# Softmax normalisation and output-projection stage regrouped into pairs of units with a longer lag, plus related changes to buffers, statistics order and slot schedule

A Trainium2 kernel in raw Bass, reviewed for correctness before it was run.

## The reference

~~~python
import numpy as np
import jax
import jax.numpy as jnp
def _softmax(x, axis=-1):
    return jax.nn.softmax(x, axis=axis)
def _gelu(x):
    return jax.nn.gelu(x, approximate=True)
def _silu(x):
    return jax.nn.silu(x)
def _sigmoid(x):
    return jax.nn.sigmoid(x)
def _layernorm(x, axis=-1, eps=1e-05):
    m = jnp.mean(x, axis=axis, keepdims=True)
    v = jnp.var(x, axis=axis, keepdims=True)
    return (x - m) / jnp.sqrt(v + eps)
def _scatter_add(tgt, idx, src, axis=0):
    return tgt.at[idx].add(src)
def _segment_sum(src, seg, n):
    return jax.ops.segment_sum(src, seg, n)
kernel_name = 'mk_flamingo_gated_d1_seqx_r8_8a0301'
def setup_inputs(seed: int=0):
    np.random.seed(seed)
    _w = jnp.asarray
    def _rec_inputs():
        import jax
        import jax.numpy as jnp
        _rk = jax.random.key(seed)
        x = -0.0002928 + 1 * jax.random.normal(jax.random.fold_in(_rk, 1), (128, 64, 128), jnp.float32)
        _lenS = 64 - jax.random.randint(jax.random.fold_in(_rk, 7), (128,), 0, max(1, 64 // 4) + 1, jnp.int32)
        _lenS2 = 64 - jax.random.randint(jax.random.fold_in(_rk, 8), (128,), 0, max(1, 64 // 4) + 1, jnp.int32)
        _ctx_1024P = jax.random.normal(jax.random.fold_in(_rk, 11), (128, 16, 128), jnp.float32)
        _ctx_1024c = jax.random.dirichlet(jax.random.fold_in(_rk, 511), 0.3 * jnp.ones((16,), jnp.float32), (128, 64))
        _ctx_1024t = jnp.einsum('bsk,bkd->bsd', _ctx_1024c, _ctx_1024P)
        _ctx_1024t = _ctx_1024t * jax.lax.rsqrt(jnp.mean(jnp.square(_ctx_1024t)) + 1e-12) * 0.953939
        ctx_1024 = -1.39393e-06 + 0.999914 * (_ctx_1024t + 0.3 * jax.random.normal(jax.random.fold_in(_rk, 611), (128, 64, 128), jnp.float32))
        _g = jax.random.normal(jax.random.fold_in(_rk, 9001), (2, 1), jnp.float32)
        _g = jnp.sign(_g) * jnp.maximum(jnp.abs(_g), 1.0) + (_g == 0) * 1.0
        g_xattn = _g[0]
        g_ffn = _g[1]
        return (x, ctx_1024, g_xattn, g_ffn)
    x, ctx_1024, g_xattn, g_ffn = _rec_inputs()
    def _L0_xattn_setup():
        import jax, jax.numpy as jnp
        import numpy as np
        D_MODEL = 128
        NUM_HEADS = 16
        D_K = D_MODEL // NUM_HEADS
        def _split_heads(x):
            B, S, _ = x.shape
            return x.reshape(B, S, NUM_HEADS, D_K).transpose(0, 2, 1, 3)
        key = jax.random.key(seed)
        ks = jax.random.split(key, 11)
        B, S = (2, 256)
        scale = 1.0 / np.sqrt(D_MODEL)
        inp = {'q': jax.random.normal(ks[0], (B, S, D_MODEL), jnp.float32), 'k': jax.random.normal(ks[1], (B, S, D_MODEL), jnp.float32), 'v': jax.random.normal(ks[2], (B, S, D_MODEL), jnp.float32), 'W_q': jax.random.normal(ks[3], (D_MODEL, D_MODEL), jnp.float32) * scale, 'b_q': jnp.zeros((D_MODEL,), jnp.float32), 'W_k': jax.random.normal(ks[4], (D_MODEL, D_MODEL), jnp.float32) * scale, 'b_k': jnp.zeros((D_MODEL,), jnp.float32), 'W_v': jax.random.normal(ks[5], (D_MODEL, D_MODEL), jnp.float32) * scale, 'b_v': jnp.zeros((D_MODEL,), jnp.float32), 'W_o': jax.random.normal(ks[6], (D_MODEL, D_MODEL), jnp.float32) * scale, 'b_o': jnp.zeros((D_MODEL,), jnp.float32)}
        return inp
    _L0_xattn_all = _L0_xattn_setup()
    _L0_xattn_in = {k: v for k, v in _L0_xattn_all.items() if k in ('W_q', 'b_q', 'W_k', 'b_k', 'W_v', 'b_v', 'W_o', 'b_o')}
    del _L0_xattn_all
    def _L0_ffn_setup():
        import jax, jax.numpy as jnp
        import numpy as np
        B, T, E, C, H, G = (2, 256, 8, 128, 256, 16)
        key = jax.random.key(seed)
        ks = jax.random.split(key, 7)
        return {'hidden_states': jax.random.normal(ks[0], (B, T, C), jnp.float32), 'w_red': jax.random.normal(ks[1], (C, G), jnp.float32) * 0.02, 'wg': jax.random.normal(ks[2], (E, G), jnp.float32), 'W1': jax.random.normal(ks[3], (E, C, H), jnp.float32) * 0.02, 'b1': jax.random.normal(ks[4], (E, H), jnp.float32) * 0.02, 'W2': jax.random.normal(ks[5], (E, H, C), jnp.float32) * 0.02, 'b2': jax.random.normal(ks[6], (E, C), jnp.float32) * 0.02}
    _L0_ffn_all = _L0_ffn_setup()
    _L0_ffn_in = {k: v for k, v in _L0_ffn_all.items() if k in ('w_red', 'wg', 'W1', 'b1', 'W2', 'b2')}
    del _L0_ffn_all
    return {'x': x, 'ctx_1024': ctx_1024, 'g_xattn': g_xattn, 'g_ffn': g_ffn, 'L0_xattn_W_q': _L0_xattn_in['W_q'], 'L0_xattn_b_q': _L0_xattn_in['b_q'], 'L0_xattn_W_k': _L0_xattn_in['W_k'], 'L0_xattn_b_k': _L0_xattn_in['b_k'], 'L0_xattn_W_v': _L0_xattn_in['W_v'], 'L0_xattn_b_v': _L0_xattn_in['b_v'], 'L0_xattn_W_o': _L0_xattn_in['W_o'], 'L0_xattn_b_o': _L0_xattn_in['b_o'], 'L0_ffn_w_red': _L0_ffn_in['w_red'], 'L0_ffn_wg': _L0_ffn_in['wg'], 'L0_ffn_W1': _L0_ffn_in['W1'], 'L0_ffn_b1': _L0_ffn_in['b1'], 'L0_ffn_W2': _L0_ffn_in['W2'], 'L0_ffn_b2': _L0_ffn_in['b2']}
def reference(x, ctx_1024, g_xattn, g_ffn, L0_xattn_W_q, L0_xattn_b_q, L0_xattn_W_k, L0_xattn_b_k, L0_xattn_W_v, L0_xattn_b_v, L0_xattn_W_o, L0_xattn_b_o, L0_ffn_w_red, L0_ffn_wg, L0_ffn_W1, L0_ffn_b1, L0_ffn_W2, L0_ffn_b2):
    import jax
    import jax.numpy as jnp
    def _L0_xattn_ref(q, k, v, W_q, b_q, W_k, b_k, W_v, b_v, W_o, b_o):
        import jax, jax.numpy as jnp
        import numpy as np
        D_MODEL = 128
        NUM_HEADS = 16
        D_K = D_MODEL // NUM_HEADS
        def _split_heads(x):
            B, S, _ = x.shape
            return x.reshape(B, S, NUM_HEADS, D_K).transpose(0, 2, 1, 3)
        qh = _split_heads(q @ W_q + b_q)
        kh = _split_heads(k @ W_k + b_k)
        vh = _split_heads(v @ W_v + b_v)
        scores = jnp.einsum('bhqd,bhkd->bhqk', qh, kh) / jnp.sqrt(jnp.asarray(D_K, qh.dtype))
        probs = jax.nn.softmax(scores, axis=-1)
        ctx = jnp.einsum('bhqk,bhkd->bhqd', probs, vh)
        B, H, S, Dk = ctx.shape
        out = ctx.transpose(0, 2, 1, 3).reshape(B, S, D_MODEL)
        return out @ W_o + b_o
    def _L0_ffn_ref(hidden_states, w_red, wg, W1, b1, W2, b2):
        import jax, jax.numpy as jnp
        import numpy as np
        B, T, E, C, H, G = (2, 256, 8, 128, 256, 16)
        b, t, c = hidden_states.shape
        x = hidden_states.reshape(-1, c)
        x_red = x @ w_red
        wg_n = wg / jnp.maximum(jnp.linalg.norm(wg, axis=1, keepdims=True), 0.0001)
        logits = x_red @ wg_n.T
        gates = jax.nn.softmax(logits, axis=1)
        scores = jnp.max(gates, axis=1)
        idx = jnp.argmax(gates, axis=1)
        h = jnp.einsum('nc,ech->neh', x, W1) + b1[None]
        h = jnp.take_along_axis(h, idx[:, None, None], axis=1)[:, 0, :]
        h = jax.nn.gelu(h, approximate=False)
        o = jnp.einsum('nh,ehc->nec', h, W2) + b2[None]
        o = jnp.take_along_axis(o, idx[:, None, None], axis=1)[:, 0, :]
        o = o * scores[:, None]
        return o.reshape(b, t, c)
    x = x + jnp.tanh(g_xattn[0]) * _L0_xattn_ref(_layernorm(x, axis=-1), ctx_1024, ctx_1024, L0_xattn_W_q, L0_xattn_b_q, L0_xattn_W_k, L0_xattn_b_k, L0_xattn_W_v, L0_xattn_b_v, L0_xattn_W_o, L0_xattn_b_o)
    x = x + jnp.tanh(g_ffn[0]) * _L0_ffn_ref(_layernorm(x, axis=-1), L0_ffn_w_red, L0_ffn_wg, L0_ffn_W1, L0_ffn_b1, L0_ffn_W2, L0_ffn_b2)
    return x
_drawn_inputs = setup_inputs
def setup_inputs(seed=0):
    import zlib
    import numpy as np
    out = dict(_drawn_inputs(seed))
    spreads = {'L0_xattn_b_q': (0.0, 0.447),
     'L0_xattn_b_k': (0.0, 0.8),
     'L0_xattn_b_v': (0.0, 0.1),
     'L0_xattn_b_o': (0.0, 0.1)}
    factors = {'L0_ffn_w_red': 8.0,
     'L0_ffn_wg': 8.0,
     'L0_ffn_W1': 8.0,
     'L0_ffn_b1': 8.0,
     'L0_ffn_W2': 8.0,
     'L0_ffn_b2': 8.0}
    for name, (base, spread) in spreads.items():
        noise = np.random.default_rng([zlib.crc32(name.encode()), seed]).standard_normal(out[name].shape)
        drawn = base * np.exp(spread * noise) if base else spread * noise
        out[name] = jnp.asarray(drawn.astype(out[name].dtype))
    for name, factor in factors.items():
        out[name] = (out[name] * factor).astype(out[name].dtype)
    return out
~~~

## The kernel before

This version passed the check below.

Parts that the change does not touch are left out, as marked.

~~~python
from contextlib import ExitStack
import concourse.bass as bass
from concourse import mybir
ALU = mybir.AluOpType
ACT = mybir.ActivationFunctionType
F32 = mybir.dt.float32
BF16 = mybir.dt.bfloat16
U32 = mybir.dt.uint32
I32 = mybir.dt.int32
AX_X = mybir.AxisListType.X
P = 128
D = 128
H = 16
DK = D // H
S = 64
B = 128
N = B * S
CU = 4
CT = CU * P
NC = N // CT
NU = N // P
RT = 4
HI = H // RT
EPS = 1e-5
ISC = float(DK) ** -0.5
NE = 8
GD = 16
HID = 256
HH = HID // P
NT = (N + NE * (P - 1)) // P
RW = D + 16
NX = NE + 1
DX = D + NX
R_MEAN, R_RSTD, R_GATE, R_ID = DX - 1, DX, DX + 1, DX + 2
ROWS = N + P
NB = 16
LAG1, LAG2, LAGV, LAGO = 4, 10, 11, 12
GROUPS = [(0, 12), (12, 24), (24, 36), (36, 44), (44, 52), (52, 56), (56, 60), (60, 64)]
LAST, LISTED = len(GROUPS) - 1, 3
EARLY = GROUPS[LISTED][1]
T1 = (EARLY * P - NE * (P - 1)) // P
T2 = NT - T1
SLOTS = NU + LAGO
def route_slots(g):
    r = GROUPS[g][1]
    if g <= LISTED:
        return r + 12, r + 13, r + 14, r + 17, r + 18, r + (19 if g < LISTED else 18)
    if g < LAST - 1:
        return r + 11, r + 12, r + 12, r + 13, r + 14, r + 14
    return r + 11, r + 11, r + 11, r + 12, r + 12, r + 13
def gated_block(nc, x, ctx_in, g_xattn, g_ffn, W_q, b_q, W_k, b_k, W_v, b_v, W_o, b_o, w_red, wg, W1, b1, W2, b2, out):
    es = ExitStack()
    with es:
        def sb(name, shape, dt=F32):
            return es.enter_context(nc.sbuf_tensor(name, shape, dt))
        def pb(name, shape, dt=F32):
            return es.enter_context(nc.psum_tensor(name, shape, dt))
        def sem(name):
            return es.enter_context(nc.semaphore(name))
# ... lines 60 to 62 left out
        records = nc.dram_tensor("records", [NE * ROWS + P, RW], F32, kind="Internal").ap()
        b2_parts = nc.dram_tensor("b2_parts", [3, NE * D], BF16, kind="Internal").ap()
# ... lines 65 to 82 left out
        mhalf = sb("mhalf", [P, CU])
        wred, wredT = sb("wred", [P, GD]), sb("wredT", [GD, P])
        wgs, wgn, wg2 = (sb(n, [NE, GD]) for n in ("wgs", "wgn", "wg2"))
        wgT = sb("wgT", [GD, NE])
        nrm = sb("nrm", [NE, 4])
        wmean = sb("wmean", [GD, 2])
        wc = sb("wc", [P, 32])
        w1 = sb("w1", [P, NE, HID])
        w2 = sb("w2", [P, NE, HH, D])
        w1l = sb("w1l", [P, NE, HID])
        bw = sb("bw", [P, 8])
        bhl = sb("bhl", [P, 3, 8], BF16)
        br = sb("br", [P, 2, 8])
        b2s = sb("b2s", [P, NE, D], BF16)
        pick = sb("pick", [P, P], BF16)
        tri, ones = sb("tri", [P, P], BF16), sb("ones", [P, P], BF16)
        XR = sb("XR", [P, NU, RW])
        X = XR[:, :, 0:D]
        XC = [sb(f"XC{i}", [P, CU, D]) for i in range(3)]
        C = [sb(f"C{i}", [P, CU, D]) for i in range(2)]
        st, mv = sb("st", [P, CU, 6]), [sb(f"mv{i}", [P, CU, 2]) for i in range(2)]
        ve, rstd = sb("ve", [P, CU]), sb("rstd", [P, CU])
        std = [sb(f"std{i}", [P, CU]) for i in range(3)]
        gsq = [sb(f"gsq{i}", [P, CU]) for i in range(2)]
        gve, dev2, bmean = sb("gve", [P, CU]), sb("dev2", [P, D]), sb("bmean", [P, 2])
        xn = sb("xn", [P, CU, D])
        xT = [sb(f"xT{i}", [P, CT]) for i in range(2)]
        cT, xwT = sb("cT", [P, CT]), sb("xwT", [P, P])
        Qf = sb("Qf", [P, CT])
        qb = [sb(f"qb{i}", [P, CT], BF16) for i in range(2)]
        kb = sb("kb", [P, CT], BF16)
        kT = [sb(f"kT{i}", [P, CU, 2, 2, S]) for i in range(3)]
        Kd = [sb(f"Kd{i}", [P, HI, CT], BF16) for i in range(2)]
        Qd = [sb(f"Qd{i}", [P, 2, CT]) for i in range(3)]
        V = [sb(f"V{i}", [P, CU, H, 32]) for i in range(3)]
        mx = [sb(f"mx{i}", [P, RT, P // RT]) for i in range(2)]
        mS = [sb(f"mS{i}", [P, P], BF16) for i in range(2)]
        MD = [sb(f"MD{i}", [P, 2, P], BF16) for i in range(2)]
        PT = [sb(f"PT{i}", [P, H, S]) for i in range(2)]
        TV = sb("TV", [P, 2 * CU, 32])
        rec = sb("rec", [P, 2 * CU, 2])
        NV = sb("NV", [P, 2 * CU, 2, DK])
        OT = [sb(f"OT{i}", [P, P]) for i in range(2)]
        rank, ebase = sb("rank", [P, NE]), sb("ebase", [P, NE])
        base = [sb(f"base{i}", [P, NE]) for i in range(len(GROUPS))]
        oh = sb("oh", [P, NU, NE], BF16)
        pos = sb("pos", [P, NU], U32)
        gn = max(b - a for a, b in GROUPS)
        ex, ey, ky = (sb(n, [P, gn, NE]) for n in ("ex", "ey", "ky"))
        col = sb("col", [P, 6, gn])
        blank = sb("blank", [P, RW])
        eid, row = sb("eid", [P, NT], I32), sb("row", [P, NT], I32)
        tile_i, tile_no = sb("tile_i", [P, T1], I32), sb("tile_no", [P, T1])
        cmpt = sb("cmpt", [P, T1, NE])
        rowf, rsum = sb("rowf", [P, T1]), sb("rsum", [P, T1])
        tl = sb("tl", [P, 10, NE])
        ti = sb("ti", [P, 2, NE], I32)
        edge = sb("edge", [P, NE + 1])
        bpos = sb("bpos", [P, NE], I32)
        rr = [sb(f"rr{i}", [P, RW]) for i in range(NB)]
        fo = [sb(f"fo{i}", [P, D]) for i in range(NB)]
        fx = [sb(f"fx{i}", [P, D]) for i in range(2)]
        fxT = [sb(f"fxT{i}", [P, P]) for i in range(2)]
        w1s = [sb(f"w1s{i}", [P, HID]) for i in range(2)]
        fgT = [sb(f"fgT{i}", [P, HH, P]) for i in range(2)]
        sc = pb("sc", [P, RT, 512])
        pv = pb("pv", [P, 512])
        m0, m1, m2 = (pb(n, [P, 512]) for n in ("m0", "m1", "m2"))
        x_in = [sem(f"x_in{i}") for i in range(3)]
        c_in = [sem(f"c_in{i}") for i in range(2)]
        qk_in, w_in = sem("qk_in"), sem("w_in")
        we_in, bp_out, bs_in, w1_in, w1_ok = (sem(n) for n in ("we_in", "bp_out", "bs_in", "w1_in", "w1_ok"))
        ident_ok, const_ok, zero_v, zero_p = sem("ident_ok"), sem("const_ok"), sem("zero_v"), sem("zero_p")
        pstep, one_ok = sem("pstep"), sem("one_ok")
        hsel_ok, vden_ok, perm_ok, brow_ok, bvb_ok, sel_ok = (sem(n) for n in ("hsel_ok", "vden_ok", "perm_ok", "brow_ok", "bvb_ok", "sel_ok"))
        bcol_ps, b16_ok, tg_ok, bvo_ps, tgbo_ok = (sem(n) for n in ("bcol_ps", "b16_ok", "tg_ok", "bvo_ps", "tgbo_ok"))
        nrm_ok, wgn_ok, wgn_ps, wsum_ok, wgT_ok, wc_ps, wc_ok = (
            sem(n) for n in ("nrm_ok", "wgn_ok", "wgn_ps", "wsum_ok", "wgT_ok", "wc_ps", "wc_ok"))
        bhl_ok = sem("bhl_ok")
        chain = sem("chain")
        st_ok, mv_ok, ve_ok, rstd_ok, xn_ok, xb_ok = (
            sem(n) for n in ("st_ok", "mv_ok", "ve_ok", "rstd_ok", "xn_ok", "xb_ok"))
        xT_ps, cT_ps, xT_sb, cT_sb = (sem(n) for n in ("xT_ps", "cT_ps", "xT_sb", "cT_sb"))
        q_ps, k_ps, v_ps = (sem(n) for n in ("q_ps", "k_ps", "v_ps"))
        qb_ok, qf_ok, kb_ok, kT_ok, v_ok = (sem(n) for n in ("qb_ok", "qf_ok", "kb_ok", "kT_ok", "v_ok"))
        kd_in = [sem(f"kd_in{i}") for i in range(2)]
        qd_in = [sem(f"qd_in{i}") for i in range(3)]
        md_ok = sem("md_ok")
        imask_ok, par_ok, bkp_ok = sem("imask_ok"), sem("par_ok"), sem("bkp_ok")
        s1_ps, mxa_ok, mx_ok, mT_ps, mS_ok, s2_ps, pt_ok = (sem(n) for n in ("s1_ps", "mxa_ok", "mx_ok", "mT_ps", "mS_ok", "s2_ps", "pt_ok"))
        pv_ps, tv_ok, rec_ok, nv_ok, ot_ok, x1_ok = (
# ... lines 174 to 186 left out
        NQK, NWI, NWE = 4, 9, 1 + NE
# ... lines 188 to 206 left out
        def _(sp):
            def load_x(c):
                sp.dma_start(XC[c % 3][:, :, :], x_t[:, CU * c:CU * c + CU]).then_inc(x_in[c % 3], 16)
            def load_c(c):
                sp.dma_start(C[c % 2][:, :, :], c_t[:, CU * c:CU * c + CU]).then_inc(c_in[c % 2], 16)
# ... lines 212 to 214 left out
            for p in range(2):
                sp.dma_start(wv[:, p, :].rearrange("k (h d) -> k h d", d=DK),
                             W_v.rearrange("k (h p d) -> p k h d", p=2, d=DK)[p]).then_inc(w_in, 16)
            sp.dma_start(wox[:, 0:D], W_o).then_inc(w_in, 16)
            sp.dma_start(gx[:, :], g_xattn.rearrange("(o n) -> o n", o=1).to_broadcast([P, 1])).then_inc(w_in, 16)
            sp.dma_start(gf[:, :], g_ffn.rearrange("(o n) -> o n", o=1).to_broadcast([P, 1])).then_inc(w_in, 16)
            sp.dma_start(bvc[:, :], b_v.rearrange("(n o) -> n o", o=1)).then_inc(w_in, 16)
            sp.dma_start(bo[:, :], b_o.rearrange("(o n) -> o n", o=1).to_broadcast([P, D])).then_inc(w_in, 16)
            sp.dma_start(wred[:, :], w_red).then_inc(w_in, 16)
            sp.dma_start(wgs[:, :], wg).then_inc(w_in, 16)
# ... lines 225 to 227 left out
            def weights(s):
                for e in range(2 * s - 2, 2 * s):
                    if 1 <= s < 5:
                        sp.dma_start(w1[:, e], W1[e]).then_inc(w1_in, 16)
                        sp.dma_start(w1l[:, e], W1[e, D - 1:D, :].to_broadcast([P, HID])).then_inc(w1_in, 16)
                for e in range(2 * s - 10, 2 * s - 8):
                    if 5 <= s < 9:
# ... lines 235 to 246 left out
            def next_loads(s):
# ... lines 248 to 250 left out
                if s + 3 < NC:
                    sp.wait_ge(xn_ok, s + 1)
                    sp.wait_ge(xb_ok, s + 1)
                    load_x(s + 3)
            for s in range(NC):
# ... lines 256 to 275 left out
            def record(i):
                q = i % NB
                if i >= NB:
                    sp.wait_ge(scat[q], 16 * (i // NB))
                if first_of_four(i):
                    row_of.update(zip(four(i), nc.values_load_multi_w_load_instructions(
                        row[0:1, four(i).start:four(i).stop], (mybir.EngineType.SP,), min_val=0, max_val=NE * ROWS,
                        skip_runtime_bounds_check_because="a count of rows, cut at the blank block's first")[1]))
                sp.dma_start(rr[q][:, :], records[bass.ds(row_of.pop(i), P), :]).then_inc(r_in[q], 16)
            sp.wait_ge(row_ok, 1)
            sp.wait_ge(rec_out, 16 * EARLY)
# ... lines 287 to 295 left out
            sp.wait_ge(blank_out, 16 * NE)
            sp.wait_ge(rec_late, 16 * (NU - EARLY))
            sp.wait_ge(row_ok, 2)
            for i in range(T1, NT):
                record(i)
            for q in range(NB):
                sp.wait_ge(scat[q], 16 * ((NT - 1 - q) // NB + 1))
        @block.gpsimd
        def _(pool):
            nc.gpsimd.memset(one[:, :], 1.0).then_inc(one_ok, 1)
            nc.gpsimd.memset(mhalf[:, :], -0.5)
            nc.gpsimd.memset(ident[:, :], 0.0).then_inc(pstep, 1)
            pool.wait_ge(pstep, 1)
            nc.gpsimd.affine_select(out=ident[:, :], in_=ident[:, :], compare_op=ALU.not_equal, fill=1.0, base=0,
                                    pattern=[[-1, P]], channel_multiplier=1).then_inc(ident_ok, 1)
            def deviation(c):
                pool.wait_ge(ve_ok, c + 1)
                nc.gpsimd.tensor_tensor(rstd[:, :], ve[:, :], mhalf[:, :], ALU.pow).then_inc(rstd_ok, 1)
                if c < 2:
                    nc.gpsimd.tensor_copy(XR[:, CU * c:CU * c + CU, R_MEAN], mv[c % 2][:, :, 0])
                else:
                    nc.gpsimd.tensor_scalar(XR[:, CU * c:CU * c + CU, R_MEAN], mv[c % 2][:, :, 0], bmean[:, 1:2], None, ALU.add)
                pool.wait_ge(rstd_ok, c + 1)
                if c >= 3:
                    pool.wait_ge(lgx_ok, c - 2)
                nc.gpsimd.tensor_tensor(std[c % 3][:, :], ve[:, :], rstd[:, :], ALU.mult).then_inc(std_ok, 1)
            def with_bias(c):
                if c < 2:
                    pool.wait_ge(std_ok, 2)
                    nc.gpsimd.tensor_scalar(XR[:, CU * c:CU * c + CU, R_MEAN], XR[:, CU * c:CU * c + CU, R_MEAN], bmean[:, 1:2], None,
                                            ALU.add)
                nc.gpsimd.tensor_tensor(X[:, CU * c:CU * c + CU, :], XC[c % 3][:, :, :],
                                        tgbo[:, :].rearrange("p (o d) -> p o d", o=1).to_broadcast([P, CU, D]),
                                        ALU.add).then_inc(xb_ok, 1)
            def norm(c):
                deviation(c)
                pool.wait_ge(xT_ps, c)
                for u in range(CU):
                    i = nc.gpsimd.tensor_scalar(xn[:, u, :], XC[c % 3][:, u, :], mv[c % 2][:, u, 0:1], rstd[:, u:u + 1],
                                                ALU.subtract, ALU.mult)
                i.then_inc(xn_ok, 1)
                with_bias(c)
            def gate_norm(c):
                pool.wait_ge(gsq_ok, CU * c + CU)
                if c >= 1:
                    pool.wait_ge(g_pay, c)
                nc.gpsimd.tensor_scalar(gve[:, :], gsq[c % 2][:, :], 1.0 / D, EPS, ALU.mult, ALU.add).then_inc(gve_ok, 1)
                pool.wait_ge(gve_ok, c + 1)
                nc.gpsimd.tensor_tensor(XR[:, CU * c:CU * c + CU, R_RSTD], gve[:, :], mhalf[:, :], ALU.pow).then_inc(g_pay, 1)
            def fold_bias(half):
                pool.wait_ge(w1_in, 16 * 2 * NE)
                r = slice(NE // 2 * half, NE // 2 * half + NE // 2)
                nc.gpsimd.tensor_tensor(w1[:, r, :], w1[:, r, :], w1l[:, r, :], ALU.subtract).then_inc(w1_ok, 1)
            def send(first, last):
                for u in range(first, last):
                    for g in range(len(GROUPS)):
                        if u == GROUPS[g][0]:
                            pool.wait_ge(pos_ok, g + 1)
                            pool.wait_ge(gate_ok, g + 1)
                    nc.gpsimd.indirect_dma_start(out=records, out_offset=bass.IndirectOffsetOnAxis(ap=pos[:, u:u + 1], axis=0),
                                                 in_=XR[:, u, :], in_offset=None).then_inc(rec_out if u < EARLY else rec_late, 16)
            nc.gpsimd.memset(V[0][:, :, :, :], 0.0).then_inc(zero_p, 1)
            nc.gpsimd.memset(V[1][:, :, :, :], 0.0).then_inc(zero_p, 1)
            deviation(0)
            deviation(1)
            pool.wait_ge(nrm_ok, 1)
            nc.gpsimd.tensor_tensor(nrm[:, 1:2], nrm[:, 0:1], nrm[:, 3:4], ALU.pow).then_inc(nrm_ok, 1)
            nc.gpsimd.memset(V[2][:, :, :, :], 0.0).then_inc(zero_p, 1)
            pool.wait_ge(tgbo_ok, 1)
            with_bias(0)
            with_bias(1)
            def constants():
# ... lines 368 to 376 left out
                nc.gpsimd.iota(tile_i[:, :], pattern=[[1, T1]], base=0, channel_multiplier=0)
                nc.gpsimd.iota(pos[:, :].bitcast(I32), pattern=[[P, NU]], base=0, channel_multiplier=1).then_inc(pstep, 1)
                pool.wait_ge(pstep, 2)
                nc.gpsimd.affine_select(out=tri[:, :], in_=tri[:, :], compare_op=ALU.is_gt, fill=0.0, base=0,
                                        pattern=[[1, P]], channel_multiplier=-1)
# ... lines 382 to 384 left out
                nc.gpsimd.memset(blank[:, R_ID:R_ID + 1].bitcast(I32), N).then_inc(const_ok, 1)
                pool.wait_ge(const_ok, 1)
                pool.dma_start(records[NE * ROWS:NE * ROWS + P, :], blank[:, :]).then_inc(fill_out, 16)
            def spread(c):
                pool.wait_ge(mS_ok, c + 1)
                if c == 0:
                    pool.wait_ge(imask_ok, 1)
                if c >= 2:
                    pool.wait_ge(s2_ps, CU * (c - 1))
                nc.gpsimd.tensor_tensor(MD[c % 2][:, :, :],
                                        mS[c % 2][:, :].rearrange("p (o t) -> p o t", o=1).to_broadcast([P, 2, P]),
                                        imask[:, :].rearrange("p (i o) -> p i o", o=1).to_broadcast([P, 2, P]),
                                        ALU.mult).then_inc(md_ok, 1)
            sent = 0
            for s in range(NC + 4):
# ... lines 400 to 412 left out
                send(sent + before, sent + before + behind)
                sent += before + behind
            for i in range(NT):
                q = i % NB
                if i == 6:
                    send(*GROUPS[LAST])
                pool.wait_ge(f_out, i + 1)
                nc.gpsimd.indirect_dma_start(
                    out=out_rows, out_offset=bass.IndirectOffsetOnAxis(ap=rr[q][:, R_ID:R_ID + 1].bitcast(U32), axis=0),
                    in_=fo[q][:, :], in_offset=None, bounds_check=N - 1, oob_is_err=False).then_inc(scat[q], 16)
        @block.scalar
        def _(act):
            act.dma_start(wk[:, :], W_k).then_inc(qk_in, 16)
            act.dma_start(wq[:, :], W_q).then_inc(qk_in, 16)
            for i, b_ in enumerate((b_q, b_k)):
                act.dma_start(brow[:, i, :], b_.rearrange("(o n) -> o n", o=1)).then_inc(qk_in, 16)
            act.wait_ge(one_ok, 1)
            nc.scalar.activation(warm[:, :], one[:, :], ACT.Copy)
            act.wait_ge(qk_in, 16 * NQK)
            def permuted(w, wp):
                nc.scalar.activation(wp[:, :].rearrange("p (t d i) -> p t d i", t=RT, d=DK),
                                     w[:, :].rearrange("p (t i d) -> p t d i", t=RT, d=DK), ACT.Copy).then_inc(perm_ok, 1)
            def permuted_biases():
                for i in range(2):
# ... lines 437 to 476 left out
            def turned_weights():
                act.wait_ge(wt_ps, 1)
                nc.scalar.activation(wt[:, :, :].rearrange("p a c -> p (a c)"), pv[:, P:3 * P], ACT.Copy).then_inc(wt_ok, 1)
            def output_logits():
                act.wait_ge(woc_ps, 1)
                nc.scalar.activation(clog[:, :], pv[:, NX:2 * NX], ACT.Copy)
                nc.scalar.activation(wox[:, D:DX], pv[:, 0:NX], ACT.Copy).then_inc(wox_ok, 1)
            def turned_context(s):
                act.wait_ge(cT_ps, s + 1)
                if s >= 1:
                    act.wait_ge(v_ps, s)
                nc.scalar.activation(cT[:, :], m1[:, :], ACT.Copy).then_inc(cT_sb, 1)
            def keys(s):
                act.wait_ge(k_ps, s + 1)
                if s >= 1:
                    act.wait_ge(kd_in[(s - 1) % 2], 16 * HI * ((s - 1) // 2 + 1))
                nc.scalar.activation(kb[:, :], m1[:, :], ACT.Identity, bias=b16[:, 1:2]).then_inc(kb_ok, 1)
            def keys_turned(s):
                if s >= 3:
# ... lines 496 to 511 left out
            for k in range(SLOTS):
                s, j = k // CU, k % CU
                n = k - LAG2
                if 0 <= n < NU:
                    act.wait_ge(s2_ps, n + 1)
                    act.wait_ge(mxa_ok, min(k - LAG1 + 1, NU))
                    if n >= 2:
                        act.wait_ge(pv_ps, pv_turn(n - 2 + LAGV))
                    pt = PT[n % 2][:, :, :].rearrange("p (t i) q -> p t (i q)", t=RT)
                    nc.scalar.activation(pt[:, 0:2], sc[:, 0:2, 256:512], ACT.Exp)
                    act.wait_ge(mx_ok, min(k - LAG1 + 1, NU))
                    nc.scalar.activation(pt[:, 2:4], sc[:, 2:4, 256:512], ACT.Exp).then_inc(pt_ok, 1)
                if k == 7:
# ... lines 525 to 531 left out
                if j == 0 and s < NC:
                    act.wait_ge(xT_ps, s + 1)
                    if s >= 2:
                        act.wait_ge(xw_ps, s - 1)
                    nc.scalar.activation(xT[s % 2][:, :], m0[:, :], ACT.Copy).then_inc(xT_sb, 1)
                if k == 0:
                    keys_turned(0)
# ... lines 539 to 546 left out
                if j == 2 and s < NC:
                    act.wait_ge(q_ps, s + 1)
                    if s >= 2:
                        act.wait_ge(s1_ps, CU * (s - 1))
                    nc.scalar.activation(qb[s % 2][:, :], m0[:, :], ACT.Identity, bias=b16[:, 0:1], scale=ISC).then_inc(qb_ok, 1)
                    if s >= 1:
                        act.wait_ge(qd_in[(s - 1) % 3], 16 * HI * ((s - 1) // 3 + 1))
                    nc.scalar.activation(Qf[:, :], m0[:, :], ACT.Identity, bias=b16[:, 0:1], scale=ISC).then_inc(qf_ok, 1)
                if j == 3 and s < NC:
                    act.wait_ge(v_ps, s + 1)
                    if s < 3:
                        act.wait_ge(zero_p, s + 1)
                    else:
                        act.wait_ge(pv_ps, pv_turn(CU * (s - 3) + CU - 1 + LAGV))
                    for p in range(2):
                        r = slice(S * p, S * p + S)
# ... lines 563 to 600 left out
        def _(dve):
# ... lines 602 to 694 left out
            def x_logits(c):
# ... lines 696 to 698 left out
                nc.vector.tensor_tensor(XR[:, CU * c:CU * c + CU, D:D + NE],
                                        m2[:, 2 * P:3 * P].rearrange("p (u r) -> p u r", u=CU)[:, :, 0:NE],
                                        std[c % 3][:, :].rearrange("p (u o) -> p u o", o=1).to_broadcast([P, CU, NE]),
                                        ALU.mult).then_inc(lgx_ok, 1)
            def split_biases():
                dve.wait_ge(we_in, 16)
# ... lines 705 to 720 left out
            def route_lead(g):
# ... lines 722 to 725 left out
                nc.vector.scalar_tensor_tensor(out=k_, in0=e_, scalar=0.0, in1=per_expert(rank[:, :], m), op0=ALU.is_equal,
                                               op1=ALU.mult).then_inc(lead_ok, 1)
            def route_pick(g):
                f, l = GROUPS[g]
# ... lines 730 to 734 left out
            def route_count(g, counts):
# ... lines 736 to 739 left out
                nc.vector.tensor_tensor(ky[:, 0:m, :], counts[:, 0:m * NE].rearrange("p (u e) -> p u e", e=NE),
                                        per_expert(start[:, :], m), ALU.add).then_inc(cnt_rd, 1)
            def route_place(g):
                f, l = GROUPS[g]
# ... lines 744 to 747 left out
                with nc.allow_low_precision("whole numbers"):
                    nc.vector.tensor_reduce(pos[:, f:l], k_, AX_X, ALU.add).then_inc(pos_ok, 1)
                dve.wait_ge(g_pay, l // CU)
                nc.vector.tensor_tensor(e_, e_, XR[:, f:l, R_RSTD:R_RSTD + 1].to_broadcast([P, m, NE]), ALU.mult).then_inc(diff_ok, 1)
            def route_gate(g):
                f, l = GROUPS[g]
# ... lines 754 to 762 left out
                link(nc.vector.reciprocal(c_[:, 4], c_[:, 3]))
                nc.vector.tensor_scalar(XR[:, f:l, R_GATE], c_[:, 4], tgf[:, 0:1], None, ALU.mult).then_inc(gate_ok, 1)
            def running(a, b):
                w = 1
# ... lines 767 to 830 left out
            def f_norm(i):
                q, p = i % NB, i % 2
                dve.wait_ge(r_in[q], 16 * (i // NB) + 16)
                if i >= 2:
                    dve.wait_ge(f_tr, i - 1)
                nc.vector.tensor_scalar(fx[p][:, 0:D - 1], rr[q][:, 0:D - 1], rr[q][:, R_MEAN:R_MEAN + 1], rr[q][:, R_RSTD:R_RSTD + 1],
                                        ALU.subtract, ALU.mult).then_inc(f_xn, 1)
            e_of = {}
            def f_weights(i):
# ... lines 840 to 850 left out
            for k in range(SLOTS):
# ... lines 852 to 856 left out
                    if c >= 2 and u == 0:
                        dve.wait_ge(mT_ps, c - 1)
                    for t, done in ((0, mxa_ok), (2, mx_ok)):
                        nc.vector.tensor_reduce(mx[c % 2][:, t:t + 2, HI * u:HI * u + HI],
                                                sc[:, t:t + 2, 0:256].rearrange("p t (i k) -> p t i k", i=HI),
                                                AX_X, ALU.max).then_inc(done, 1)
                n = k - LAGV
                if 0 <= n < NU:
                    dve.wait_ge(pv_ps, pv_turn(k))
                    nc.vector.transpose(TV[:, :, :].rearrange("p a r -> p (a r)"), pv[:, 0:2 * P]).then_inc(tv_ok, 1)
                n = k - LAGO
                if 0 <= n < NU:
                    dve.wait_ge(pv_ps, pv_turn(k))
                    dve.wait_ge(xb_ok, n // CU + 1)
                    dve.wait_ge(lgx_ok, n // CU + 1)
                    nc.vector.scalar_tensor_tensor(out=XR[:, n, 0:DX], in0=pv[:, 2 * P:2 * P + DX], scalar=tg[:, 0:1], in1=XR[:, n, 0:DX],
                                                   op0=ALU.mult, op1=ALU.add).then_inc(x1_ok, 1)
                n = k - LAGV
                if 0 <= n < NU:
                    dve.wait_ge(tv_ok, n + 1)
                    nc.vector.reciprocal(rec[:, :, :], TV[:, :, 2 * DK:2 * DK + 2]).then_inc(rec_ok, 1)
                if 2 * CU <= k + 6 < NU:
                    stat_sum(k + 6)
                if 0 <= n < NU:
                    dve.wait_ge(rec_ok, n + 1)
                    nc.vector.tensor_tensor(NV[:, :, :, :], TV[:, :, 0:2 * DK].rearrange("p a (l d) -> p a l d", l=2),
                                            rec[:, :, :].rearrange("p a (l o) -> p a l o", o=1).to_broadcast([P, 2 * CU, 2, DK]),
                                            ALU.mult).then_inc(nv_ok, 1)
                if 2 * CU <= k + 7 < NU:
                    stat(k + 7)
                if 0 <= n < NU:
                    dve.wait_ge(nv_ok, n + 1)
                    nc.vector.transpose(OT[n % 2][:, :], NV[:, :, :, :].rearrange("p a l d -> p (a l d)")).then_inc(ot_ok, 1)
                if j == 1 and 2 <= s < NC + 2:
                    x_logits(s - 2)
                if k == 1:
                    gate_weights()
                    make_masks()
                if k == 2:
                    bias_row()
                if 5 <= k < 7:
                    i = nc.vector.memset(Qd[2][:, k - 5, :], 0.0)
# ... lines 899 to 920 left out
                if k in (SLOTS - 4, SLOTS - 3):
                    f_weights(k - SLOTS + 4)
                if k >= SLOTS - 3:
                    f_norm(k - SLOTS + 3)
            def f_end(i):
                q = i % NB
                dve.wait_ge(f_o, i + 1)
                if i >= NB:
                    dve.wait_ge(scat[q], 16 * (i // NB))
                nc.vector.scalar_tensor_tensor(out=fo[q][:, :], in0=(m0, m1)[i % 2][:, 0:D], scalar=rr[q][:, R_GATE:R_GATE + 1],
                                               in1=rr[q][:, 0:D], op0=ALU.mult, op1=ALU.add).then_inc(f_out, 1)
            for k in range(2, NT + 2):
                if k == 6:
                    route_count(LAST, last_count)
                if k + 1 < NT:
                    f_norm(k + 1)
                if k == 2:
                    route_peak(LAST)
                    route_lead(LAST)
# ... lines 940 to 951 left out
        def _(pe):
# ... lines 953 to 958 left out
            def setup_out():
                pe.wait_ge(bvb_ok, 1)
                pe.wait_ge(b16_ok, 1)
                nc.tensor.matmul(m2[:, 128:128 + D], bvb[:, :], wox[:, 0:D], start=True, stop=True).then_inc(bvo_ps, 1)
            def setup_gate():
                pe.wait_ge(w_in, 16 * NWI)
                pe.wait_ge(tgbo_ok, 1)
                nc.tensor.transpose(m2[0:GD, 0:P], wred[:, :], ident[:, :])
                pe.wait_ge(wgn_ok, 1)
                nc.tensor.transpose(m2[0:GD, P:P + NE], wgn[:, :], ident[0:NE, 0:NE]).then_inc(wgn_ps, 1)
            def setup_turn():
                nc.tensor.transpose(pv[:, P:2 * P], wox[:, 0:D], ident[:, :])
                nc.tensor.transpose(pv[:, 2 * P:3 * P], tgbo[:, :], ident[:, :]).then_inc(wt_ps, 1)
            def setup_logits():
                pe.wait_ge(wt_ok, 1)
# ... lines 974 to 978 left out
            def setup_gate_end():
                pe.wait_ge(wgT_ok, 2)
                nc.tensor.matmul(m2[:, 0:NE], wredT[:, :], wgT[:, :], start=True, stop=True).then_inc(wc_ps, 1)
            def scores2(n):
                c, u = n // CU, n % CU
# ... lines 984 to 1015 left out
            def scores(k):
                n = k - LAG2
                if 0 <= n < NU:
# ... lines 1019 to 1026 left out
                    else:
                        pe.wait_ge(pt_ok, n)
                    pe.wait_ge(mx_ok, min(k - LAG1, NU))
                    scores2(n)
            def count(g, o):
# ... lines 1032 to 1041 left out
            def values(k):
# ... lines 1043 to 1046 left out
                if no >= 1:
                    pe.wait_ge(x1_ok, min(no, NU))
                last = None
                if 0 <= n < NU:
                    c, u = n // CU, n % CU
                    pe.wait_ge(pt_ok, n + 1)
                    if u == 0:
                        pe.wait_ge(v_ok, c + 1)
                    if n >= 1:
                        pe.wait_ge(tv_ok, n)
                    vf = V[c % 3][:, :, :, :].rearrange("p u h r -> p (u h r)")
                    for i in range(2):
                        for b in range(2):
                            for t in range(RT):
                                at = 32 * (H * u + 8 * b + 2 * t + i)
                                last = nc.tensor.matmul(
                                    pv[32 * t:32 * t + 32, P * b:P * b + P].rearrange("p (h i q) -> p i h q", h=2, i=2)[:, i],
                                    vf[:, at:at + 32], PT[n % 2][:, HI * t + 2 * b + i, :].rearrange("p (h q) -> p h q", h=2),
                                    start=True, stop=True, skip_group_check=True)
                if 0 <= no < NU:
                    pe.wait_ge(ot_ok, no + 1)
                    last = nc.tensor.matmul(pv[:, 2 * P:2 * P + DX], OT[no % 2][:, :], wox[:, :], start=True, stop=True,
                                            skip_group_check=True)
                if last is not None:
                    last.then_inc(pv_ps, 1)
            def x_logits(c):
                pe.wait_ge(xT_sb, c + 1)
                pe.wait_ge(wc_ok, 1)
                if c >= 1:
                    pe.wait_ge(lgx_ok, c)
                for u in range(CU):
                    i = nc.tensor.matmul(m2[32 * u:32 * u + 32, P:2 * P], wc[:, :], xT[c % 2][:, P * u:P * u + P],
# ... lines 1079 to 1087 left out
            def keys(s):
                pe.wait_ge(cT_sb, s + 1)
                if s == 0:
                    pe.wait_ge(perm_ok, 1)
                nc.tensor.matmul(m1[:, :], wkp[:, :], cT[:, :], start=True, stop=True).then_inc(k_ps, 1)
            def f_rows(k):
                pe.wait_ge(f_xn, k + 1)
                nc.tensor.transpose(sc[:, k % 2, 0:P], fx[k % 2][:, :], ident[:, :]).then_inc(f_tr, 1)
            def f_hidden(k):
                p = k % 2
# ... lines 1098 to 1105 left out
            for k in range(SLOTS):
                s, j = k // CU, k % CU
                scores(k)
                peaks(k)
                if k == SLOTS - 1:
                    f_hidden(0)
                    f_rows(1)
                values(k)
                if k == SLOTS - 2:
                    f_rows(0)
                if j == 3 and 1 <= s < NC + 1:
                    x_logits(s - 1)
                if j == 0 and s < NC:
                    if s == 0:
                        context(0)
                        keys(0)
                        setup_attention()
                    pe.wait_ge(xn_ok, s + 1)
                    if s >= 1:
                        pe.wait_ge(qf_ok, s)
# ... lines 1126 to 1130 left out
                if j == 0 and 2 <= s < NC + 2:
                    pe.wait_ge(xwT_ok, s - 1)
                    nc.tensor.transpose(m2[:, 2 * P:3 * P], xwT[:, :], ident[:, :]).then_inc(xwt_ps, 1)
                    pe.wait_ge(mx_ok, CU * (s - 1))
                    nc.tensor.transpose(m2[:, 0:P], mx[s % 2][:, :, :].rearrange("p t r -> p (t r)"),
# ... lines 1136 to 1138 left out
                if j == 2 and s < NC:
# ... lines 1140 to 1142 left out
                    if k - 1 in count_at:
                        pe.wait_ge(cnt_rd, count_at[k - 1] + 1)
                    nc.tensor.matmul(m0[:, :], wqp[:, :], xT[s % 2][:, :], start=True, stop=True).then_inc(q_ps, 1)
                if j == 3 and s < NC:
                    pe.wait_ge(kb_ok, s + 1)
# ... lines 1148 to 1165 left out
                if k in count_at:
                    pe.wait_ge(xT_sb, min(s + 1, NC))
                    pe.wait_ge(qf_ok, min(s, NC))
                    count(count_at[k], m0)
            pe.wait_ge(eid_ok, 1)
# ... lines 1171 to 1206 left out
_INS = ["x", "ctx_1024", "g_xattn", "g_ffn", "L0_xattn_W_q", "L0_xattn_b_q", "L0_xattn_W_k", "L0_xattn_b_k",
        "L0_xattn_W_v", "L0_xattn_b_v", "L0_xattn_W_o", "L0_xattn_b_o", "L0_ffn_w_red", "L0_ffn_wg",
        "L0_ffn_W1", "L0_ffn_b1", "L0_ffn_W2", "L0_ffn_b2"]
def kernel(**inputs):
# ... lines 1211 to 1216 left out
    for name in _INS:
        a = _np.ascontiguousarray(inputs[name])
        arrays[f"in_{name}"] = a
        args.append(nc.dram_tensor(f"in_{name}", a.shape, _mybir.dt.from_np(a.dtype), kind="ExternalInput").ap())
    args.append(nc.dram_tensor("out_0", (B, S, D), F32, kind="ExternalOutput").ap())
# ... lines 1222 to 1225 left out
~~~

## The change

The change cuts Vector-engine instruction count in the attention tail. Two units of transposed attention output are collected in `TV`, and one reciprocal, one multiply and one block transpose then serve both, with the output projection moved one slot later (`LAGO` 13). The reciprocals live in unused columns of the `pv` PSUM bank, `w1l` shares storage with the `fo` buffers, and layer-norm statistics run in pairs on the alternate slots. GpSimd adds a precomputed negative mean instead of subtracting, and the late routing slots and the logit matmul are moved to suit.

~~~diff
--- before.py
+++ after.py
@@ -33,9 +33,9 @@
 DX = D + NX
 R_MEAN, R_RSTD, R_GATE, R_ID = DX - 1, DX, DX + 1, DX + 2
 ROWS = N + P
 NB = 16
-LAG1, LAG2, LAGV, LAGO = 4, 10, 11, 12
+LAG1, LAG2, LAGV, LAGO = 4, 10, 11, 13
 GROUPS = [(0, 12), (12, 24), (24, 36), (36, 44), (44, 52), (52, 56), (56, 60), (60, 64)]
 LAST, LISTED = len(GROUPS) - 1, 3
 EARLY = GROUPS[LISTED][1]
 T1 = (EARLY * P - NE * (P - 1)) // P
@@ -45,10 +45,10 @@
     r = GROUPS[g][1]
     if g <= LISTED:
         return r + 12, r + 13, r + 14, r + 17, r + 18, r + (19 if g < LISTED else 18)
     if g < LAST - 1:
-        return r + 11, r + 12, r + 12, r + 13, r + 14, r + 14
-    return r + 11, r + 11, r + 11, r + 12, r + 12, r + 13
+        return r + 12, r + 13, r + 13, r + 14, r + 15, r + 15
+    return r + 12, r + 12, r + 12, r + 13, r + 13, r + 14
 def gated_block(nc, x, ctx_in, g_xattn, g_ffn, W_q, b_q, W_k, b_k, W_v, b_v, W_o, b_o, w_red, wg, W1, b1, W2, b2, out):
     es = ExitStack()
     with es:
         def sb(name, shape, dt=F32):
@@ -88,9 +88,8 @@
         wmean = sb("wmean", [GD, 2])
         wc = sb("wc", [P, 32])
         w1 = sb("w1", [P, NE, HID])
         w2 = sb("w2", [P, NE, HH, D])
-        w1l = sb("w1l", [P, NE, HID])
         bw = sb("bw", [P, 8])
         bhl = sb("bhl", [P, 3, 8], BF16)
         br = sb("br", [P, 2, 8])
         b2s = sb("b2s", [P, NE, D], BF16)
@@ -100,9 +99,9 @@
         X = XR[:, :, 0:D]
         XC = [sb(f"XC{i}", [P, CU, D]) for i in range(3)]
         C = [sb(f"C{i}", [P, CU, D]) for i in range(2)]
         st, mv = sb("st", [P, CU, 6]), [sb(f"mv{i}", [P, CU, 2]) for i in range(2)]
-        ve, rstd = sb("ve", [P, CU]), sb("rstd", [P, CU])
+        ve, rstd, nmean = sb("ve", [P, CU]), sb("rstd", [P, CU]), sb("nmean", [P, CU])
         std = [sb(f"std{i}", [P, CU]) for i in range(3)]
         gsq = [sb(f"gsq{i}", [P, CU]) for i in range(2)]
         gve, dev2, bmean = sb("gve", [P, CU]), sb("dev2", [P, D]), sb("bmean", [P, 2])
         xn = sb("xn", [P, CU, D])
@@ -118,12 +117,11 @@
         mx = [sb(f"mx{i}", [P, RT, P // RT]) for i in range(2)]
         mS = [sb(f"mS{i}", [P, P], BF16) for i in range(2)]
         MD = [sb(f"MD{i}", [P, 2, P], BF16) for i in range(2)]
         PT = [sb(f"PT{i}", [P, H, S]) for i in range(2)]
-        TV = sb("TV", [P, 2 * CU, 32])
-        rec = sb("rec", [P, 2 * CU, 2])
-        NV = sb("NV", [P, 2 * CU, 2, DK])
-        OT = [sb(f"OT{i}", [P, P]) for i in range(2)]
+        TV = sb("TV", [P, 2, 2 * CU, 32])
+        NV = sb("NV", [P, 2, 2 * CU, 2, DK])
+        OT = [sb(f"OT{i}", [P, 2, P]) for i in range(2)]
         rank, ebase = sb("rank", [P, NE]), sb("ebase", [P, NE])
         base = [sb(f"base{i}", [P, NE]) for i in range(len(GROUPS))]
         oh = sb("oh", [P, NU, NE], BF16)
         pos = sb("pos", [P, NU], U32)
@@ -139,15 +137,18 @@
         ti = sb("ti", [P, 2, NE], I32)
         edge = sb("edge", [P, NE + 1])
         bpos = sb("bpos", [P, NE], I32)
         rr = [sb(f"rr{i}", [P, RW]) for i in range(NB)]
-        fo = [sb(f"fo{i}", [P, D]) for i in range(NB)]
+        fo_all = sb("fo_all", [P, NB, D])
+        fo = [fo_all[:, i, :] for i in range(NB)]
+        w1l = fo_all[:, :, :].rearrange("p (e h) c -> p e (h c)", e=NE)
         fx = [sb(f"fx{i}", [P, D]) for i in range(2)]
         fxT = [sb(f"fxT{i}", [P, P]) for i in range(2)]
         w1s = [sb(f"w1s{i}", [P, HID]) for i in range(2)]
         fgT = [sb(f"fgT{i}", [P, HH, P]) for i in range(2)]
         sc = pb("sc", [P, RT, 512])
         pv = pb("pv", [P, 512])
+        rec = pv[:, 400:432].rearrange("p (b a l) -> p b a l", b=2, l=2)
         m0, m1, m2 = (pb(n, [P, 512]) for n in ("m0", "m1", "m2"))
         x_in = [sem(f"x_in{i}") for i in range(3)]
         c_in = [sem(f"c_in{i}") for i in range(2)]
         qk_in, w_in = sem("qk_in"), sem("w_in")
@@ -159,10 +160,10 @@
         nrm_ok, wgn_ok, wgn_ps, wsum_ok, wgT_ok, wc_ps, wc_ok = (
             sem(n) for n in ("nrm_ok", "wgn_ok", "wgn_ps", "wsum_ok", "wgT_ok", "wc_ps", "wc_ok"))
         bhl_ok = sem("bhl_ok")
         chain = sem("chain")
-        st_ok, mv_ok, ve_ok, rstd_ok, xn_ok, xb_ok = (
-            sem(n) for n in ("st_ok", "mv_ok", "ve_ok", "rstd_ok", "xn_ok", "xb_ok"))
+        st_ok, mv_ok, ve_ok, rstd_ok, nmean_ok, xn_ok, xb_ok = (
+            sem(n) for n in ("st_ok", "mv_ok", "ve_ok", "rstd_ok", "nmean_ok", "xn_ok", "xb_ok"))
         xT_ps, cT_ps, xT_sb, cT_sb = (sem(n) for n in ("xT_ps", "cT_ps", "xT_sb", "cT_sb"))
         q_ps, k_ps, v_ps = (sem(n) for n in ("q_ps", "k_ps", "v_ps"))
         qb_ok, qf_ok, kb_ok, kT_ok, v_ok = (sem(n) for n in ("qb_ok", "qf_ok", "kb_ok", "kT_ok", "v_ok"))
         kd_in = [sem(f"kd_in{i}") for i in range(2)]
@@ -314,8 +315,9 @@
                 if c < 2:
                     nc.gpsimd.tensor_copy(XR[:, CU * c:CU * c + CU, R_MEAN], mv[c % 2][:, :, 0])
                 else:
                     nc.gpsimd.tensor_scalar(XR[:, CU * c:CU * c + CU, R_MEAN], mv[c % 2][:, :, 0], bmean[:, 1:2], None, ALU.add)
+                    nc.gpsimd.tensor_scalar(nmean[:, :], mv[c % 2][:, :, 0], -1.0, None, ALU.mult).then_inc(nmean_ok, 1)
                 pool.wait_ge(rstd_ok, c + 1)
                 if c >= 3:
                     pool.wait_ge(lgx_ok, c - 2)
                 nc.gpsimd.tensor_tensor(std[c % 3][:, :], ve[:, :], rstd[:, :], ALU.mult).then_inc(std_ok, 1)
@@ -328,12 +330,13 @@
                                         tgbo[:, :].rearrange("p (o d) -> p o d", o=1).to_broadcast([P, CU, D]),
                                         ALU.add).then_inc(xb_ok, 1)
             def norm(c):
                 deviation(c)
+                pool.wait_ge(nmean_ok, c - 1)
                 pool.wait_ge(xT_ps, c)
                 for u in range(CU):
-                    i = nc.gpsimd.tensor_scalar(xn[:, u, :], XC[c % 3][:, u, :], mv[c % 2][:, u, 0:1], rstd[:, u:u + 1],
-                                                ALU.subtract, ALU.mult)
+                    i = nc.gpsimd.tensor_scalar(xn[:, u, :], XC[c % 3][:, u, :], nmean[:, u:u + 1], rstd[:, u:u + 1],
+                                                ALU.add, ALU.mult)
                 i.then_inc(xn_ok, 1)
                 with_bias(c)
             def gate_norm(c):
                 pool.wait_ge(gsq_ok, CU * c + CU)
@@ -418,9 +421,9 @@
                     send(*GROUPS[LAST])
                 pool.wait_ge(f_out, i + 1)
                 nc.gpsimd.indirect_dma_start(
                     out=out_rows, out_offset=bass.IndirectOffsetOnAxis(ap=rr[q][:, R_ID:R_ID + 1].bitcast(U32), axis=0),
-                    in_=fo[q][:, :], in_offset=None, bounds_check=N - 1, oob_is_err=False).then_inc(scat[q], 16)
+                    in_=fo[q], in_offset=None, bounds_check=N - 1, oob_is_err=False).then_inc(scat[q], 16)
         @block.scalar
         def _(act):
             act.dma_start(wk[:, :], W_k).then_inc(qk_in, 16)
             act.dma_start(wq[:, :], W_q).then_inc(qk_in, 16)
@@ -862,32 +865,37 @@
                                                 AX_X, ALU.max).then_inc(done, 1)
                 n = k - LAGV
                 if 0 <= n < NU:
                     dve.wait_ge(pv_ps, pv_turn(k))
-                    nc.vector.transpose(TV[:, :, :].rearrange("p a r -> p (a r)"), pv[:, 0:2 * P]).then_inc(tv_ok, 1)
-                n = k - LAGO
-                if 0 <= n < NU:
+                    nc.vector.transpose(TV[:, n % 2, :, :].rearrange("p a r -> p (a r)"), pv[:, 0:2 * P]).then_inc(tv_ok, 1)
+                no = k - LAGO
+                if 0 <= no < NU:
                     dve.wait_ge(pv_ps, pv_turn(k))
-                    dve.wait_ge(xb_ok, n // CU + 1)
-                    dve.wait_ge(lgx_ok, n // CU + 1)
-                    nc.vector.scalar_tensor_tensor(out=XR[:, n, 0:DX], in0=pv[:, 2 * P:2 * P + DX], scalar=tg[:, 0:1], in1=XR[:, n, 0:DX],
+                    dve.wait_ge(xb_ok, no // CU + 1)
+                    dve.wait_ge(lgx_ok, no // CU + 1)
+                    nc.vector.scalar_tensor_tensor(out=XR[:, no, 0:DX], in0=pv[:, 2 * P:2 * P + DX], scalar=tg[:, 0:1], in1=XR[:, no, 0:DX],
                                                    op0=ALU.mult, op1=ALU.add).then_inc(x1_ok, 1)
-                n = k - LAGV
-                if 0 <= n < NU:
+                if 0 <= n < NU and n % 2 == 1:
                     dve.wait_ge(tv_ok, n + 1)
-                    nc.vector.reciprocal(rec[:, :, :], TV[:, :, 2 * DK:2 * DK + 2]).then_inc(rec_ok, 1)
-                if 2 * CU <= k + 6 < NU:
-                    stat_sum(k + 6)
-                if 0 <= n < NU:
-                    dve.wait_ge(rec_ok, n + 1)
-                    nc.vector.tensor_tensor(NV[:, :, :, :], TV[:, :, 0:2 * DK].rearrange("p a (l d) -> p a l d", l=2),
-                                            rec[:, :, :].rearrange("p a (l o) -> p a l o", o=1).to_broadcast([P, 2 * CU, 2, DK]),
+                    nc.vector.reciprocal(rec[:, :, :, :].rearrange("p b a l -> p (b a) l"),
+                                         TV[:, :, :, 2 * DK:2 * DK + 2].rearrange("p b a l -> p (b a) l")).then_inc(rec_ok, 1)
+                if k % 2 == 1:
+                    for m in (k + 7, k + 8):
+                        if 2 * CU <= m < NU:
+                            stat(m)
+                    for m in (k + 5, k + 6):
+                        if 2 * CU <= m < NU:
+                            stat_sum(m)
+                if 0 <= n < NU and n % 2 == 1:
+                    q = n // 2
+                    dve.wait_ge(rec_ok, q + 1)
+                    nc.vector.tensor_tensor(NV[:, :, :, :, :].rearrange("p b a l d -> p (b a) l d"),
+                                            TV[:, :, :, 0:2 * DK].rearrange("p b a (l d) -> p (b a) l d", l=2),
+                                            rec[:, :, :, :].rearrange("p b a (l o) -> p (b a) l o", o=1).to_broadcast([P, 4 * CU, 2, DK]),
                                             ALU.mult).then_inc(nv_ok, 1)
-                if 2 * CU <= k + 7 < NU:
-                    stat(k + 7)
-                if 0 <= n < NU:
-                    dve.wait_ge(nv_ok, n + 1)
-                    nc.vector.transpose(OT[n % 2][:, :], NV[:, :, :, :].rearrange("p a l d -> p (a l d)")).then_inc(ot_ok, 1)
+                    dve.wait_ge(nv_ok, q + 1)
+                    nc.vector.transpose(OT[q % 2][:, :, :].rearrange("p b t -> p (b t)"),
+                                        NV[:, :, :, :, :].rearrange("p b a l d -> p (b a l d)")).then_inc(ot_ok, 1)
                 if j == 1 and 2 <= s < NC + 2:
                     x_logits(s - 2)
                 if k == 1:
                     gate_weights()
@@ -926,9 +934,9 @@
                 q = i % NB
                 dve.wait_ge(f_o, i + 1)
                 if i >= NB:
                     dve.wait_ge(scat[q], 16 * (i // NB))
-                nc.vector.scalar_tensor_tensor(out=fo[q][:, :], in0=(m0, m1)[i % 2][:, 0:D], scalar=rr[q][:, R_GATE:R_GATE + 1],
+                nc.vector.scalar_tensor_tensor(out=fo[q], in0=(m0, m1)[i % 2][:, 0:D], scalar=rr[q][:, R_GATE:R_GATE + 1],
                                                in1=rr[q][:, 0:D], op0=ALU.mult, op1=ALU.add).then_inc(f_out, 1)
             for k in range(2, NT + 2):
                 if k == 6:
                     route_count(LAST, last_count)
@@ -1053,8 +1061,10 @@
                     if u == 0:
                         pe.wait_ge(v_ok, c + 1)
                     if n >= 1:
                         pe.wait_ge(tv_ok, n)
+                    if n >= 2:
+                        pe.wait_ge(nv_ok, n // 2)
                     vf = V[c % 3][:, :, :, :].rearrange("p u h r -> p (u h r)")
                     for i in range(2):
                         for b in range(2):
                             for t in range(RT):
@@ -1063,10 +1073,10 @@
                                     pv[32 * t:32 * t + 32, P * b:P * b + P].rearrange("p (h i q) -> p i h q", h=2, i=2)[:, i],
                                     vf[:, at:at + 32], PT[n % 2][:, HI * t + 2 * b + i, :].rearrange("p (h q) -> p h q", h=2),
                                     start=True, stop=True, skip_group_check=True)
                 if 0 <= no < NU:
-                    pe.wait_ge(ot_ok, no + 1)
-                    last = nc.tensor.matmul(pv[:, 2 * P:2 * P + DX], OT[no % 2][:, :], wox[:, :], start=True, stop=True,
+                    pe.wait_ge(ot_ok, no // 2 + 1)
+                    last = nc.tensor.matmul(pv[:, 2 * P:2 * P + DX], OT[no // 2 % 2][:, no % 2, :], wox[:, :], start=True, stop=True,
                                             skip_group_check=True)
                 if last is not None:
                     last.then_inc(pv_ps, 1)
             def x_logits(c):
@@ -1112,9 +1122,9 @@
                     f_rows(1)
                 values(k)
                 if k == SLOTS - 2:
                     f_rows(0)
-                if j == 3 and 1 <= s < NC + 1:
+                if (j == 2 and 2 <= s < NC + 1) or k == CU + 3:
                     x_logits(s - 1)
                 if j == 0 and s < NC:
                     if s == 0:
                         context(0)
~~~

## The check

The check is the build for the chip, then a run in the instruction-level simulator with its race detector on. The run must end, and the outputs must be finite and agree with the reference within bounds. The ways it can end:

A. it passes
B. a data race: two accesses to the same memory (SBUF, PSUM or DRAM) that nothing orders, a PSUM bank conflict among them
C. a semaphore race: a wait that different increments can meet, or an increment or clear that is not ordered with a wait and can change what the wait sees
D. deadlock or hang: instructions wait on each other for ever, whether the build finds the cycle, the simulator stops, or the run times out
E. NaN or inf turns up in an output or on the way
F. wrong values: finite, but they differ from the reference by more than the check allows
G. a read of memory that was never written or still holds another tile's data, or an access out of bounds
H. the build refuses the kernel: no space, an operand or instruction that the hardware rules do not allow, or a check of the builder such as low-precision accumulation
I. the chip stops the program with an error

## The review, before the run

**`rec` in the `pv` bank (least trust).** The Vector engine now writes and reads columns 400:432 of a bank the PE rewrites every slot. The PE's own columns end at 2·128+137 = 393, so the data is disjoint, but the PSUM page asks for ordering by bank.
- For odd n at slot k, DVE writes `rec` after `pv_ps` of slot k and reads it in the NV multiply, which increments `nv_ok` to (n+1)/2.
- The PE's next write to the bank is n+1, behind `pe.wait_ge(nv_ok, n // 2)`, the same number.
- At slot 75 n = 64 is out of range and that wait is skipped. The projection for `no` = 62 waits `ot_ok` ≥ 32, which follows `nv_ok` 32.
- The transpose and x1 reads stay covered by `tv_ok` and `x1_ok`.
- No matmul falls between the `rec` write and its read. NV has one PSUM operand.

**Counts.** `rec_ok`, `nv_ok` and `ot_ok` now reach 32.
- Projection `no` at slot no+13 waits `ot_ok` no//2+1. Pair q finishes at slot 2q+12, so the wait always looks one or two slots back and makes no cycle.
- `pv_ps` still increments once in each slot 11..76.

**`TV`, `NV`, `OT`.**
- `TV[n % 2]` is rewritten only after DVE waited `nv_ok` for the previous pair.
- `NV` is rewritten after a `pv_ps` wait whose PE slot already waited for that `ot_ok`.
- `OT[q % 2]` is last read at slot 2q+14 and rewritten at 2q+16, after `pv_ps`.
- Index `no // 2 % 2`, `no % 2` matches the writer. Each half is 128 columns, so the 32×32 blocks do not cross it.
- In `TV` the b stride 256 equals 8·32, so `(b a)` merges.

**Statistics.** Each m in 8..63 gets one `stat` (slot m−7 or m−8) and one `stat_sum` (m−5 or m−6). `st[:, u]` is reused four units later, after its sum. The last sum of chunk c stays at slot 4c−3. `stat` now waits for the next x load before that sum. The load depends on `xn_ok` and `xb_ok` three chunks back, so there is no cycle.

**`nmean`.** It is written in `deviation(c)` for c ≥ 2, so the count is c−1, matching `pool.wait_ge(nmean_ok, c - 1)`. Its reuse follows `rstd`, which the same instructions read and which is rewritten behind the same `ve_ok` wait. Adding the negated mean gives the same value as subtracting.

**`w1l` inside `fo_all`.** 16·128 = 8·256 elements per partition. GpSimd reads `w1l` in `fold_bias` before `w1_ok`. The first `fo` write is in `f_end`, after `f_o`, which needs a hidden matmul on folded weights. It is ordered provided the unshown `w1` reader waits `w1_ok`, which its own read already requires.

**Logit matmul.** For c ≥ 1 it moves to slot 4s+2. It writes `m2`, whose readers include the max copy and the DVE logit read. `scores(k)` in that slot starts chunk s−2 and needs `MD`, hence `mS_ok`. The DVE read is covered by `lgx_ok`. The first chunk stays at slot 7, so the setup use of `m2` is unchanged.

**Routing.** x1 of unit r−1 lands at slot r+12.
- Early groups start peak there. Late groups already used the same slot as x1 before, and now move by one.
- Early counts stay at r+17 ≡ 1 mod 4, between the `m0` uses. Late counts fall at 66, 70 and 73, after the last q matmul at 62.
- `f_weights` and `f_norm` move with `SLOTS`.

**Doubt left.** The GpSimd loop body is not shown. `gate_norm` now depends on x1 one slot later. `spread(s-2)` is needed at slot 4s+2 and x1 arrives at 4s, so a cycle needs an unlikely order there.

**Space and build.** SBUF use falls, one semaphore is added, and the PSUM write is fp32.

A 0.80, B 0.06, C 0.01, D 0.07, E 0.01, F 0.02, G 0.01, H 0.02, I 0.00

Forecast: A

## The result

The version passed the check. It also gave the right result on a Trainium2 chip.

## Which parts matter

Each of these was run through the same check:

- the change without its part at lines 422 to 930 (from `in_=fo[q][:, :], in_offset=None, bounds_check=N - 1, oob_is_err=False)`) of the kernel before: was refused by the build ("ValueError: Input dims and shape must have the same length. input_dims = [["p"], ["a"], ["r"]], input_shape = [128, 2, 8, 32] /   line 1227, in kernel: gated_block(nc, *args) /   line 603, in gated_block: @block.vector")
- the change without its part at lines 1057 to 1116 (from `vf = V[c % 3][:, :, :, :].rearrange("p u h r -> p (u h r)")`) of the kernel before: was refused by the build ("AssertionError: matmul output partition dimension mismatch: expected 256 (lhsT free dimension), but got 128 /   line 1230, in kernel: gated_block(nc, *args) /   line 959, in gated_block: @block.tensor")

## Why

**Why the `pv` bank is safe.** `rec = pv[:, 400:432]` puts Vector-engine data in the bank that TensorE fills. TensorE's columns end at 256 + 137 = 393, so no bytes overlap. The PSUM page of the Trainium skill still forbids two engines in one bank and quadrant at once, so order is needed, not only disjoint columns.

For the first pair, PE slot 12 writes unit 1. DVE slot 12 waits for that slot's `pv_ps`, transposes, and writes `rec`. It then reads `rec` in the multiply that increments `nv_ok` to 1. PE slot 13 handles unit 2 and must first pass `pe.wait_ge(nv_ok, n // 2)`, which is 1. In general, for odd n, unit n+1 waits for (n+1)/2, exactly the pair just finished.

Without that wait, `tv_ok` reaching 2 could let PE write the bank while DVE still uses `rec` (not run). At slot 75 there is no unit 64, but the projection of unit 62 waits `ot_ok` 32, which comes after `nv_ok` 32.

**Why nothing hangs.** In `values`, PE waits `ot_ok` before its projection, and that projection carries the slot's `pv_ps` increment. DVE waits for that slot's `pv_ps` before the transpose that begins its work on the unit, and produces `ot_ok` at the end of the pair's work. With `LAGO` 13, unit 0 is projected at slot 13 and its pair finished at DVE slot 12. Had `LAGO` stayed 12, PE slot 12 would wait for an `ot_ok` that DVE slot 12 gives only after the `pv_ps` PE is holding back (not run).

**Buffers of the pair.**
- `TV[:, n % 2]` is rewritten after DVE has waited `nv_ok` for the previous pair.
- `OT[q % 2]` is written at slot 2q+12, last read at 2q+14 and rewritten at 2q+16.
- PE's `OT[no // 2 % 2][:, no % 2, :]` picks the half that unit filled.

**Statistics and mean.** On odd k, `stat` takes k+7 and k+8, and `stat_sum` takes k+5 and k+6. Each unit 8..63 therefore occurs once in each, with the sum two slots later. `nmean_ok` starts at chunk 2, so `c - 1` is the right count. Adding the negated mean equals subtracting it.

**Schedule.** The residual of unit r−1 now lands at slot r+12. The late groups in `route_slots` move from r+11 to r+12, and the listed groups already started there. For chunks after the first, the logit matmul moves to slot 4s+2, after `scores(k)` has begun chunk s−2 in that slot.

**Shared storage.** `fo_all` holds 16·128 = 8·256 elements per partition, so the view for `w1l` fits exactly.

**What the evidence settles.** The full change passed the check with the race detector on, and gave the right result on a chip. Each run with a part left out failed in the build: "Input dims and shape must have the same length" for the Vector part, and "expected 256 (lhsT free dimension), but got 128" for the TensorE part. Those show that the parts are tied by shape; they say nothing of any wait. No run removes a single wait or lag. The bodies of `pv_turn`, `stat`, `route_peak`, the GpSimd slot loop and the reader of `w1_ok` are left out above, so their share rests on the passing runs.

## On a chip

A simulator pass leaves open real engine timing. Two engines meeting in the `pv` bank would, the PSUM page says, raise an error and corrupt data. The printed waits rule that meeting out for `rec`, provided `pv_turn`, left out above, gives the slot's count, and the chip run gave the right result. That run covers only the timings it met.

## The review in hindsight

The forecast was right. The deciding step was to treat `rec` as a matter of bank order instead of columns, and to match "`pe.wait_ge(nv_ok, n // 2)`, the same number" to the pair DVE had just finished. It also closed the tail at slot 75, where that wait is skipped.

The cycle check was sound, since it placed pair q at slot 2q+12 and the projection at `no`+13. It stopped at "makes no cycle" without showing that the old `LAGO` of 12 would have made one, which is what explains the new lag.

Its remaining doubt, the GpSimd loop, lay in lines left out above, and the run closed it.

## What to carry to other kernels

When two loop trips are batched into one step, recount each semaphore in the new unit. Check that the consumer's lag reaches past the second trip, or the consumer's own completion signal may be what the batch waits for.

When spare columns of a PSUM bank become scratch, order the engines by bank and quadrant, from the scratch write to its last read. Then check the last trips, where a range test skips the usual wait. A build refusal over shapes, with a part left out, shows that the shapes belong together, not that the ordering is right.
